# A change to a kernel

A Trainium2 kernel in Tile for eight cores. Each change is traced through the code before it is run; then its result is given, and at the end why.

## The inputs

From the reference program:

~~~python
kernel_name = 'mk_prb_d1_jaxref_r8_286d53'
~~~

The reference program's inputs, by name, type and shape, before any split over the cores:

~~~text
L0_attn_hidden_states: bfloat16 [2, 1024, 256]
L0_attn_Wq: bfloat16 [256, 2048]
L0_attn_Wk: bfloat16 [256, 512]
L0_attn_Wv: bfloat16 [256, 512]
L0_attn_Wo: bfloat16 [2048, 256]
L0_ffn_Wg: bfloat16 [256, 8]
L0_ffn_w1: bfloat16 [8, 256, 1024]
L0_ffn_w2: bfloat16 [8, 1024, 256]
~~~

## The kernel

This version passes the check below.

~~~python
import numpy as np
from concourse import mybir
import concourse.bass as bass
F32 = mybir.dt.float32
BF = mybir.dt.bfloat16
F16 = mybir.dt.float16
I32 = mybir.dt.int32
U32 = mybir.dt.uint32
AF = mybir.ActivationFunctionType
ALU = mybir.AluOpType
AX = mybir.AxisListType
GROUP = [list(range(8))]
EPS = 1e-5
def input_shard_spec():
    e8 = ("core_a", "core_b", "hbm")
    kv = ("core_b", "hbm")
    return {
        "L0_attn_Wq": (None, kv),
        "L0_attn_Wk": (None, kv),
        "L0_attn_Wv": (None, kv),
        "L0_attn_Wo": (kv, None),
        "L0_ffn_w1": (e8, None, None),
        "L0_ffn_w2": (e8, None, None),
    }
def _tables():
    d, n = 128, 1024
    inv = (1.0 / np.float32(10000.0) ** (np.arange(0, d, 2, dtype=np.float32) / np.float32(d))).astype(np.float32)
    f = np.arange(n, dtype=np.float32)[:, None] * inv[None, :]
    c, s = np.cos(f).T, np.sin(f).T
    cos = np.concatenate([c, c], 0).astype(np.float16)
    sin = np.concatenate([-s, s], 0).astype(np.float16)
    return cos, sin
def kernel(tc, ins, outs):
    nc = tc.nc
    x = ins["L0_attn_hidden_states"]
    xf = x.rearrange("b t d -> (b t) d")
    wq_d, wk_d, wv_d, wo_d = (ins["L0_attn_W" + s] for s in "qkvo")
    wg_d, w1_d, w2_d = ins["L0_ffn_Wg"], ins["L0_ffn_w1"], ins["L0_ffn_w2"]
    out = outs[0]
    cos_np, sin_np = _tables()
    cos_d = nc.inline_tensor(cos_np, name="rope_cos")
    sin_d = nc.inline_tensor(sin_np, name="rope_sin")
    pid_s = nc.sync.partition_id()
    pid_v = nc.vector.partition_id()
    nc.scalar.preload_act_table_set("natural_log_exp_and_others")
    with tc.sbuf_pool(name="sb", bufs=1) as sb, tc.sbuf_pool(name="wk", bufs=2) as wkp, \
         tc.psum_pool(name="ps", bufs=2) as ps, tc.tile_pool(name="dr", bufs=1, space=bass.MemoryType.DRAM) as dr:
        def psS():
            return ps.tile([128, 512], F32, name="S", tag="S", bufs=2)
        def psM(cols=512, dt=F32):
            return ps.tile([128, cols], dt, name="m", tag="m", bufs=2)
        def psG(cols=512, dt=F32):
            return ps.tile([128, cols], dt, name="g", tag="g", bufs=2)
        def psS16(cols, dt):
            return ps.tile([128, cols], dt, name="S", tag="S", bufs=2)
        def psY(cols=258, dt=F32):
            return ps.tile([128, cols], dt, name="y", tag="y", bufs=2)
        xb = sb.tile([128, 8, 256], BF, name="xb")
        xo = sb.tile([128, 2, 256], BF, name="xo")
        xbd = lambda g: xf[bass.ds((pid_s // 4) * 1024 + g * 512, 512), :].rearrange("(n p) d -> p n d", p=128)
        nc.sync.dma_start(out=xb[:, 0:4, :], in_=xbd(0))
        nc.sync.dma_start(out=xo[:], in_=xf[bass.ds(pid_s * 256, 256), :].rearrange("(n p) d -> p n d", p=128))
        nc.sync.dma_start(out=xb[:, 4:8, :], in_=xbd(1))
        wk = sb.tile([128, 2, 128], BF, name="wk")
        nc.scalar.dma_start(out=wk[:], in_=wk_d.rearrange("(k p) e -> p k e", p=128))
        wg = sb.tile([128, 2, 8], BF, name="wg")
        nc.scalar.dma_start(out=wg[:], in_=wg_d.rearrange("(k p) e -> p k e", p=128))
        wq = sb.tile([128, 2, 512], BF, name="wq")
        nc.sync.dma_start(out=wq[:], in_=wq_d.rearrange("(k p) e -> p k e", p=128))
        cos = sb.tile([128, 1024], F16, name="cos")
        sin = sb.tile([128, 1024], F16, name="sin")
        nc.sync.dma_start(out=cos[:], in_=cos_d[:])
        nc.sync.dma_start(out=sin[:], in_=sin_d[:])
        wv = sb.tile([128, 2, 128], BF, name="wv")
        nc.sync.dma_start(out=wv[:], in_=wv_d.rearrange("(k p) e -> p k e", p=128))
        w1 = sb.tile([128, 2, 1024], BF, name="w1")
        w2 = sb.tile([128, 8, 256], BF, name="w2")
        wo = sb.tile([128, 4, 256], BF, name="wo")
        xfin = sb.tile([128, 2, 256], BF, name="xfin")
        xt = x.rearrange("b (c s a) d -> s c a b d", c=8, s=8)
        def late_loads():
            for i in range(2):
                nc.sync.dma_start(out=moe_d[i * 1024:(i + 1) * 1024, :].rearrange("(p n) d -> p (n d)", p=128), in_=zero[:])
            nc.sync.dma_start(out=wo[:], in_=wo_d.rearrange("(k p) f -> p k f", p=128))
            nc.sync.dma_start(out=w1[:], in_=w1_d[0].rearrange("(k p) f -> p k f", p=128))
            nc.sync.dma_start(out=w2[:], in_=w2_d[0].rearrange("(k p) f -> p k f", p=128))
            for c in range(8):
                nc.sync.dma_start(out=xfin[c * 16:(c + 1) * 16], in_=xt[bass.ds(pid_s, 1), c].rearrange("s a b d -> (s a) b d"))
        epst = sb.tile([128, 1], F32, name="epst")
        nc.gpsimd.memset(epst[:], EPS)
        ident = sb.tile([128, 128], BF, name="ident")
        identh = sb.tile([128, 128], F16, name="identh")
        identf = sb.tile([128, 128], F32, name="identf")
        caus = sb.tile([128, 128], BF, name="caus")
        tri = sb.tile([128, 128], BF, name="tri")
        ones = sb.tile([128, 128], BF, name="ones")
        twos = sb.tile([128, 1], BF, name="twos")
        iota_r = sb.tile([128, 128], BF, name="iota_r")
        nc.gpsimd.memset(ones[:], 1.0)
        nc.gpsimd.memset(twos[:], 2.0)
        for t, op in ((ident, ALU.is_equal), (identh, ALU.is_equal), (identf, ALU.is_equal), (caus, ALU.is_ge), (tri, ALU.is_gt)):
            nc.gpsimd.affine_select(t[:], ones[:], pattern=[[1, 128]], compare_op=op, fill=0.0, base=0, channel_multiplier=-1)
        nc.gpsimd.iota(iota_r[:], pattern=[[1, 128]], base=0, channel_multiplier=0, allow_small_or_imprecise_dtypes=True)
        cst = sb.tile([128, 16, 6], BF, name="cst")
        lo_i = sb.tile([128, 3, 16], I32, name="lo_i")
        nc.gpsimd.memset(cst[:], 0.0)
        nc.gpsimd.iota(cst[:, :, 0], pattern=[[128, 16]], base=-4096, channel_multiplier=0, allow_small_or_imprecise_dtypes=True)
        nc.gpsimd.iota(cst[:, :, 1], pattern=[[1, 2], [32, 8]], base=0, channel_multiplier=0, allow_small_or_imprecise_dtypes=True)
        nc.gpsimd.iota(cst[:, :, 2], pattern=[[0, 16]], base=0, channel_multiplier=1, allow_small_or_imprecise_dtypes=True)
        nc.gpsimd.iota(lo_i[:, 0], pattern=[[0, 16]], base=0, channel_multiplier=1)
        nc.vector.tensor_single_scalar(lo_i[:, 1], lo_i[:, 0], 4, ALU.arith_shift_right)
        nc.vector.tensor_single_scalar(lo_i[:, 2], lo_i[:, 0], 15, ALU.bitwise_and)
        nc.vector.tensor_scalar(cst[:, :, 3], lo_i[:, 1], 256.0, -4096.0, ALU.mult, ALU.add)
        nc.vector.tensor_scalar(cst[:, :, 5], lo_i[:, 2], 2.0, None, ALU.mult)
        tieb = sb.tile([128, 8], F32, name="tieb")
        nc.gpsimd.iota(tieb[:], pattern=[[1, 8]], base=0, channel_multiplier=0, allow_small_or_imprecise_dtypes=True)
        iota5 = sb.tile([128, 5], BF, name="iota5")
        nc.gpsimd.iota(iota5[:], pattern=[[1, 5]], base=0, channel_multiplier=0, allow_small_or_imprecise_dtypes=True)
        zero = sb.tile([128, 2048], BF, name="zero")
        nc.gpsimd.memset(zero[:].bitcast(F32), 0.0)
        moe_d = dr.tile([2048, 256], BF, name="moe_d")
        xg = sb.tile([128, 5, 256], BF, name="xg")
        nc.gpsimd.memset(xg[:].bitcast(F32), 0.0)
        z16 = sb.tile([128, 16], F32, name="z16")
        nc.gpsimd.memset(z16[:], 0.0)
        vx = sb.tile([128, 8, 129], BF, name="vx")
        nc.gpsimd.memset(vx[:, :, 128:129], 2.0)
        def exchange(dst, src, stream, **pat):
            with tc.collective(replica_groups=GROUP, shared_outs=[dst], sems=1, stream=stream) as cc:
                n = cc.remote_dma_broadcast_einops(dst, src, remote_sem=cc.sems[0], **pat)
                return cc.wait_inc(cc.sems[0], n, acquire=[dst])
        def layer_stats(src, n, tag):
            st = sb.tile([128, n, 6], F32, name="st" + tag)
            mv = sb.tile([128, n, 2], F32, name="mv" + tag)
            for i in range(n):
                nc.vector.bn_stats(st[:, i, :], src[:, i, :])
            for i in range(n):
                nc.vector.bn_aggr(mv[:, i, :], st[:, i, :])
            rs = sb.tile([128, n], F32, name="rs" + tag)
            nc.scalar.activation(rs[:], mv[:, :, 1], AF.Ln, bias=epst[:])
            nc.scalar.activation(rs[:], rs[:], AF.Exp, scale=-0.5)
            return mv, rs
        def normalise(dst, src, mv, rs, n, tag):
            nb = sb.tile([128, n], F32, name="nb" + tag)
            nc.vector.scalar_tensor_tensor(nb[:], mv[:, :, 0], -1.0, rs[:], ALU.mult, ALU.mult)
            for i in range(n):
                if i % 3 == 1:
                    nc.scalar.activation(dst[:, i, :], src[:, i, :], AF.Identity, scale=rs[:, i:i + 1], bias=nb[:, i:i + 1])
                else:
                    nc.vector.tensor_scalar(dst[:, i, :], src[:, i, :], mv[:, i, 0:1], rs[:, i:i + 1], ALU.subtract, ALU.mult)
        def transpose_to(dst, src, t0, ntiles, evac, idt, dt, pst):
            for k in range(2):
                p = pst(1024, dt)
                for i in range(ntiles):
                    nc.tensor.transpose(p[:, i * 128:(i + 1) * 128], src[:, t0 + i, k * 128:(k + 1) * 128], idt[:])
                evac(dst[:, k, t0 * 128:(t0 + ntiles) * 128], p[:, 0:ntiles * 128])
        warm = psY(512)
        for i in range(11):
            nc.tensor.matmul(warm[:], lhsT=ident[:], rhs=ones[:].unsqueeze(1).broadcast_to([128, 4, 128]), start=True, stop=True)
        xn = sb.tile([128, 8, 256], F16, name="xn")
        xnT = sb.tile([128, 2, 1024], F16, name="xnT")
        ek = sb.tile([128, 1024], BF, name="ek")
        l1 = sb.tile([128, 1024], F32, name="l1", tag="l1")
        kb = sb.tile([128, 1024], F16, name="kb")
        ksw = sb.tile([128, 1024], F16, name="ksw")
        kw = sb.tile([128, 1024], F16, name="kw")
        krot = sb.tile([128, 1024], F16, name="krot")
        G = sb.tile([128, 8, 128], F32, name="G", tag="G")
        Gf = G[:].rearrange("p c t -> p (c t)")
        qrot = sb.tile([128, 8, 4, 128], F16, name="qrot")
        eq = sb.tile([128, 8, 4, 128], BF, name="eq")
        qt = sb.tile([128, 8, 4, 128], BF, name="qt")
        rzq = sb.tile([128, 8, 4], F32, name="rzq")
        rzk = sb.tile([128, 8], F32, name="rzk")
        vg = sb.tile([128, 8, 128], BF, name="vg")
        Gm = sb.tile([128, 8], F32, name="Gm")
        D = sb.tile([128, 8, 128], F32, name="D")
        Ep = sb.tile([128, 8, 128], BF, name="Ep")
        En = sb.tile([128, 8, 128], BF, name="En")
        Fd = sb.tile([128, 7], F32, name="Fd")
        Fc = sb.tile([128, 7], F32, name="Fc")
        kt = sb.tile([128, 1024], BF, name="kt")
        ktT = sb.tile([128, 8, 128], BF, name="ktT")
        v3 = lambda a: a.rearrange("p (c t) -> p c t", c=4)
        def proj(p, w, g):
            for k in range(2):
                nc.tensor.matmul(p[:], lhsT=w(k), rhs=xnT[:, k, g * 512:(g + 1) * 512], start=k == 0, stop=k == 1)
        def ln_group(g):
            mvb, rsb = layer_stats(xb[:, g * 4:g * 4 + 4], 4, "b%d" % g)
            normalise(xn[:, g * 4:g * 4 + 4], xb[:, g * 4:g * 4 + 4], mvb, rsb, 4, "b%d" % g)
            transpose_to(xnT, xn, g * 4, 4, nc.scalar.copy, identh, F16, psS16)
        def k_group(g):
            ts = slice(g * 512, (g + 1) * 512)
            kp = psY(512)
            proj(kp, lambda k: wk[:, k, :], g)
            nc.vector.tensor_copy(kb[:, ts], kp[:])
            nc.scalar.activation(ek[:, ts], kp[:], AF.Exp)
            nc.sync.dma_start(out=ksw[0:64, ts], in_=kb[64:128, ts])
            nc.sync.dma_start(out=ksw[64:128, ts], in_=kb[0:64, ts])
            nc.scalar.activation(l1[:, ts], ek[:, ts], AF.Ln, bias=1.0)
            nc.vector.tensor_tensor_scan(Gf[:, ts], kp[:], l1[:, ts], 0.0 if g == 0 else Gf[:, 511:512], ALU.add, ALU.subtract)
        def k_rope(g):
            ts = slice(g * 512, (g + 1) * 512)
            (nc.gpsimd if g else nc.vector).tensor_mul(kw[:, ts], kb[:, ts], cos[:, ts])
            nc.vector.tensor_mul(ksw[:, ts], ksw[:, ts], sin[:, ts])
            nc.vector.tensor_add(krot[:, ts], kw[:, ts], ksw[:, ts])
        qbt = {}
        def q_group(g):
            c4 = slice(g * 4, g * 4 + 4)
            ts = slice(g * 512, (g + 1) * 512)
            qbt[g] = qb = sb.tile([128, 4, 512], F16, name="qb%d" % g)
            for hp in range(2):
                qc = wkp.tile([128, 2, 512], F16, name="qc")
                qsw = wkp.tile([128, 2, 512], F16, name="qsw")
                hs = slice(hp * 2, hp * 2 + 2)
                for j in range(2):
                    h = hp * 2 + j
                    qp = psM()
                    proj(qp, lambda k: wq[:, k, h * 128:(h + 1) * 128], g)
                    nc.scalar.copy(qb[:, h, :], qp[:])
                nc.sync.dma_start(out=qsw[0:64], in_=qb[64:128, hs])
                nc.sync.dma_start(out=qsw[64:128], in_=qb[0:64, hs])
                cs2 = cos[:, ts].unsqueeze(1).broadcast_to([128, 2, 512])
                sn2 = sin[:, ts].unsqueeze(1).broadcast_to([128, 2, 512])
                nc.gpsimd.tensor_mul(qc[:], qb[:, hs], cs2)
                nc.vector.tensor_mul(qsw[:], qsw[:], sn2)
                qo = qrot[:, c4, hs, :].rearrange("p c h t -> p h c t")
                h4 = lambda a: a[:].rearrange("p h (c t) -> p h c t", c=4)
                nc.vector.tensor_add(qo, h4(qc), h4(qsw))
        def v_group(g):
            c4 = slice(g * 4, g * 4 + 4)
            vp = psG()
            for c in range(4):
                for k in range(2):
                    nc.tensor.matmul(vp[:, c * 128:(c + 1) * 128], lhsT=xnT[:, k, (g * 4 + c) * 128:(g * 4 + c + 1) * 128], rhs=wv[:, k, :], start=k == 0, stop=k == 1)
            nc.scalar.copy(vx[:, c4, 0:128], v3(vp[:]))
            zk = psG(4)
            for c in range(4):
                nc.tensor.matmul(zk[:, c:c + 1], lhsT=ek[:, (g * 4 + c) * 128:(g * 4 + c + 1) * 128], rhs=ones[:, 0:1], start=True, stop=True)
            nc.vector.reciprocal(rzk[:, c4], zk[:, 0:4])
            nc.gpsimd.tensor_mul(vg[:, c4], vx[:, c4, 0:128], rzk[:, c4].unsqueeze(2).broadcast_to([128, 4, 128]))
        def decay(g):
            c4 = slice(g * 4, g * 4 + 4)
            ts = slice(g * 512, (g + 1) * 512)
            nc.vector.tensor_copy(Gm[:, c4], G[:, c4, 63])
            nc.gpsimd.tensor_sub(D[:, c4], G[:, c4], Gm[:, c4].unsqueeze(2).broadcast_to([128, 4, 128]))
            nc.scalar.activation(En[:, c4], D[:, c4], AF.Exp, scale=-1.0 / 16)
            nc.scalar.activation(Ep[:, c4], D[:, c4], AF.Exp, scale=1.0 / 16)
            f = slice(0, 3) if g == 0 else slice(3, 7)
            f1 = slice(f.start + 1, f.stop + 1)
            nc.vector.tensor_sub(Fd[:, f], Gm[:, f1], Gm[:, f])
            nc.scalar.activation(Fc[:, f], Fd[:, f], AF.Exp, scale=1.0 / 16)
            nc.vector.tensor_mul(kt[:, ts], ek[:, ts], En[:, c4].rearrange("p c t -> p (c t)"))
            p = psG(512, BF)
            for c in range(4):
                nc.tensor.transpose(p[:, c * 128:(c + 1) * 128], kt[:, (g * 4 + c) * 128:(g * 4 + c + 1) * 128], ident[:])
            nc.scalar.copy(ktT[:, c4].rearrange("p c d -> p (c d)"), p[:])
        def q_features(g):
            c4 = slice(g * 4, g * 4 + 4)
            for h in range(4):
                nc.scalar.activation(eq[:, c4, h, :], v3(qbt[g][:, h, :]), AF.Exp)
            for c in range(g * 4, g * 4 + 4):
                nc.gpsimd.tensor_mul(qt[:, c], eq[:, c], Ep[:, c].unsqueeze(1).broadcast_to([128, 4, 128]))
            zq = psG(16)
            for c in range(4):
                for h in range(4):
                    nc.tensor.matmul(zq[:, c * 4 + h:c * 4 + h + 1], lhsT=eq[:, g * 4 + c, h, :], rhs=twos[:], start=True, stop=True)
            nc.vector.reciprocal(rzq[:, c4].rearrange("p c h -> p (c h)"), zq[:, 0:16])
        lgs = {}
        def logits():
            mvo, rso = layer_stats(xo, 2, "o")
            xoT = sb.tile([128, 2, 256], BF, name="xoT")
            transpose_to(xoT, xo, 0, 2, nc.vector.tensor_copy, ident, BF, psG)
            lg = psG(64)
            for n in range(2):
                for k in range(2):
                    nc.tensor.matmul(lg[:, n * 8:n * 8 + 8], lhsT=xoT[:, k, n * 128:(n + 1) * 128], rhs=wg[:, k, 0:8], start=k == 0, stop=k == 1)
            for k in range(2):
                nc.tensor.matmul(lg[:, 16:24], lhsT=ones[:], rhs=wg[:, k, 0:8], start=k == 0, stop=k == 1)
            lgm = sb.tile([128, 2, 8], F32, name="lgm")
            cs = sb.tile([128, 8], F32, name="cs")
            nc.vector.tensor_copy(cs[:], lg[:, 16:24])
            tmp8 = sb.tile([128, 2, 8], F32, name="tmp8")
            for n in range(2):
                nc.vector.scalar_tensor_tensor(tmp8[:, n, :], cs[:], mvo[:, n, 0:1], lg[:, n * 8:n * 8 + 8], ALU.mult, ALU.subtract)
                nc.vector.tensor_scalar(tmp8[:, n, :], tmp8[:, n, :], rso[:, n:n + 1], -1.0, ALU.mult, ALU.mult)
                nc.vector.scalar_tensor_tensor(lgm[:, n, :], tieb[:], -2.0 ** -22, tmp8[:, n, :], ALU.mult, ALU.add)
            lgT = sb.tile([16, 128], F32, name="lgT")
            pt = psG(128)
            nc.tensor.transpose(pt[0:16, :], lgm[:].rearrange("p n e -> p (n e)"), identf[:])
            nc.vector.tensor_copy(lgT[:], pt[0:16, :])
            lgs[0] = LGT = sb.tile([16, 8, 128], F32, name="LGT")
            exchange(LGT[:], lgT[:], "lg", repeat="R p t -> S p R t")
        idx = sb.tile([128, 10], U32, name="idx")
        def route():
            LGT = lgs[0]
            rp = psG(256)
            for r in range(8):
                nc.tensor.transpose(rp[:, r * 16:r * 16 + 16], LGT[:, r, :], identf[0:16, 0:16])
            LG = sb.tile([128, 16, 8], F32, name="LG")
            nc.vector.tensor_copy(LG[:].rearrange("p t e -> p (t e)"), rp[:, 0:128])
            m1 = sb.tile([128, 16], F32, name="m1")
            nc.vector.reduce_max(m1[:], LG[:], axis=AX.X)
            eqm = sb.tile([128, 16, 8], F32, name="eqm")
            nc.vector.tensor_tensor(eqm[:], LG[:], m1[:].unsqueeze(2).broadcast_to([128, 16, 8]), ALU.is_equal)
            L2 = sb.tile([128, 16, 8], F32, name="L2")
            nc.vector.scalar_tensor_tensor(L2[:], eqm[:], -1e30, LG[:], ALU.mult, ALU.add)
            m2 = sb.tile([128, 16], F32, name="m2")
            nc.vector.reduce_max(m2[:], L2[:], axis=AX.X)
            sel = sb.tile([128, 16], BF, name="sel")
            nc.vector.tensor_tensor(sel[:], LG[:, :, bass.ds(pid_v, 1)].rearrange("p t e -> p (t e)"), m2[:], ALU.is_ge)
            nc.tensor.matmul(rp[:, 128:144], lhsT=tri[:], rhs=sel[:], start=True, stop=True)
            nc.tensor.matmul(rp[:, 144:160], lhsT=ones[:], rhs=sel[:], start=True, stop=True)
            tot = sb.tile([128, 16], F32, name="tot")
            nc.vector.tensor_copy(tot[:], rp[:, 144:160])
            inc = sb.tile([128, 16], F32, name="inc")
            nc.vector.tensor_tensor_scan(inc[:], tot[:], z16[:], 4096.0, ALU.add, ALU.add)
            pos = sb.tile([128, 16], F32, name="pos")
            nc.vector.tensor_sub(pos[:], inc[:], tot[:])
            nc.vector.tensor_add(pos[:], pos[:], rp[:, 128:144])
            posi = sb.tile([128, 16], I32, name="posi")
            nc.vector.scalar_tensor_tensor(posi[:], sel[:], -4096.0, pos[:], ALU.mult, ALU.add)
            rgi = sb.tile([128, 2, 16], I32, name="rgi")
            nc.vector.tensor_single_scalar(rgi[:, 0], posi[:], 127, ALU.bitwise_and)
            nc.vector.tensor_single_scalar(rgi[:, 1], posi[:], 7, ALU.arith_shift_right)
            rg = sb.tile([128, 2, 16], F32, name="rg")
            nc.vector.tensor_copy(rg[:], rgi[:])
            gm = sb.tile([128, 16, 5], BF, name="gm")
            nc.vector.tensor_tensor(gm[:], iota5[:].unsqueeze(1).broadcast_to([128, 16, 5]),
                                    rg[:, 1].unsqueeze(2).broadcast_to([128, 16, 5]), ALU.is_equal)
            oh = sb.tile([128, 16, 128], BF, name="oh")
            for n in range(16):
                nc.vector.tensor_scalar(oh[:, n, :], iota_r[:], rg[:, 0, n:n + 1], None, ALU.is_equal)
            Rr = sb.tile([128, 16, 6, 5], BF, name="Rr")
            nc.vector.tensor_tensor(Rr[:], gm[:].unsqueeze(2).broadcast_to([128, 16, 6, 5]),
                                    cst[:].unsqueeze(3).broadcast_to([128, 16, 6, 5]), ALU.mult)
            ip = rp[:, 160:170]
            for n in range(16):
                for k in range(3):
                    nc.tensor.matmul(ip, lhsT=oh[:, n, :], rhs=Rr[:, n, 2 * k:2 * k + 2, :].rearrange("p a b -> p (a b)"), start=n == 0 and k == 0, stop=n == 15 and k == 2)
            nc.vector.tensor_scalar_add(idx[:], ip, 4096.0)
            for s in range(5):
                nc.gpsimd.indirect_dma_start(out=xg[:, s, :], out_offset=None, in_=xf, in_offset=bass.IndirectOffsetOnAxis(ap=idx[:, s:s + 1], axis=0), oob_is_err=False)
        part = sb.tile([128, 8, 256], BF, name="part")
        Sp = sb.tile([128, 8, 128], BF, name="Sp")
        gnt, ynt = {}, {}
        Tc = [None]
        def state(c):
            U = psG(128)
            nc.tensor.matmul(U[:], lhsT=ktT[:, c, :], rhs=vg[:, c, :], start=True, stop=True)
            T = wkp.tile([128, 128], F32, name="T")
            if c == 0:
                nc.vector.tensor_copy(T[:], U[:])
            else:
                nc.vector.scalar_tensor_tensor(T[:], Tc[0][:], Fc[:, c - 1:c], U[:], ALU.mult, ALU.add)
            Tc[0] = T
            nc.scalar.activation(Sp[:, c + 1], T[:], AF.Copy, scale=Fc[:, c:c + 1])
        def gla(c):
            qc = qt[:, c].rearrange("p h t -> p (h t)")
            a = psG()
            nc.tensor.matmul(a[:], lhsT=kt[:, c * 128:(c + 1) * 128], rhs=qc, start=True, stop=True)
            Am = wkp.tile([128, 4, 128], BF, name="Am")
            nc.vector.scalar_tensor_tensor(Am[:], a[:].rearrange("p (h t) -> p h t", h=4), rzk[:, c:c + 1], caus[:].unsqueeze(1).broadcast_to([128, 4, 128]), ALU.mult, ALU.mult)
            go = psG()
            for h in range(4):
                nc.tensor.matmul(go[:, h * 128:(h + 1) * 128], lhsT=Am[:, h, :], rhs=vx[:, c, 0:128], start=True, stop=c == 0)
                if c > 0:
                    nc.tensor.matmul(go[:, h * 128:(h + 1) * 128], lhsT=qt[:, c, h, :], rhs=Sp[:, c], start=False, stop=True)
            gnt[c] = gn = wkp.tile([128, 4, 128], BF, name="gn", bufs=4)
            nc.vector.tensor_mul(gn[:], go[:].rearrange("p (h d) -> p h d", h=4), rzq[:, c].unsqueeze(2).broadcast_to([128, 4, 128]))
        def soft(c):
            PT = wkp.tile([128, 8, 512], BF, name="PT")
            qr = qrot[:, c].rearrange("p h t -> p (h t)")
            for i in [c] + list(range(c)):
                s = psS()
                nc.tensor.matmul(s[:], lhsT=krot[:, i * 128:(i + 1) * 128], rhs=qr, start=True, stop=True)
                nc.scalar.activation(PT[:, i, :], s[:], AF.Exp, scale=128 ** -0.5)
                if i == c:
                    nc.gpsimd.affine_select(PT[:, c, :], PT[:, c, :], pattern=[[0, 4], [1, 128]], compare_op=ALU.is_ge, fill=0.0, base=0, channel_multiplier=-1)
            ynt[c] = yn = wkp.tile([128, 4, 128], BF, name="yn", bufs=3)
            for hp in range(2):
                y = psY()
                for j in range(2):
                    h = hp * 2 + j
                    order = [0, c] + list(range(1, c)) if c else [0]
                    for n, i in enumerate(order):
                        nc.tensor.matmul(y[:, j * 129:j * 129 + 129], lhsT=PT[:, i, h * 128:(h + 1) * 128], rhs=vx[:, i, :], start=n == 0, stop=n == c)
                y2 = y[:].rearrange("p (b d) -> p b d", b=2)
                rl = wkp.tile([128, 2], F32, name="rl")
                nc.vector.reciprocal(rl[:], y2[:, :, 128])
                nc.vector.tensor_mul(yn[:, hp * 2:hp * 2 + 2], y2[:, :, 0:128], rl[:].unsqueeze(2).broadcast_to([128, 2, 128]))
        def fin(c):
            o = psM()
            for h in range(4):
                nc.tensor.matmul(o[:, h * 128:(h + 1) * 128], lhsT=gnt[c][:, h, :], rhs=ident[:], start=True, stop=False)
                nc.tensor.matmul(o[:, h * 128:(h + 1) * 128], lhsT=ynt[c][:, h, :], rhs=ident[:], start=False, stop=True)
            oT = wkp.tile([128, 4, 128], BF, name="oT")
            nc.scalar.copy(oT[:].rearrange("p h t -> p (h t)"), o[:])
            w = psM(256)
            for h in range(4):
                nc.tensor.matmul(w[:], lhsT=oT[:, h, :], rhs=wo[:, h, :], start=h == 0, stop=h == 3)
            nc.scalar.copy(part[:, c, :], w[:])
        hT = sb.tile([128, 8, 640], BF, name="hT")
        def moe_in():
            mvg, rsg = layer_stats(xg, 5, "g")
            xgn = sb.tile([128, 5, 256], F16, name="xgn")
            normalise(xgn, xg, mvg, rsg, 5, "g")
            xgT = sb.tile([128, 2, 640], F16, name="xgT")
            transpose_to(xgT, xgn, 0, 5, nc.scalar.copy, identh, F16, psM)
            gl = psM(40)
            for s in range(5):
                for k in range(2):
                    nc.tensor.matmul(gl[:, s * 8:s * 8 + 8], lhsT=xgT[:, k, s * 128:(s + 1) * 128], rhs=wg[:, k, 0:8], start=k == 0, stop=k == 1)
            gl3 = gl[:, 0:40].rearrange("p (s e) -> p s e", s=5)
            gx = sb.tile([128, 5], F32, name="gx")
            nc.vector.reduce_max(gx[:], gl3, axis=AX.X)
            ge = sb.tile([128, 5, 8], F32, name="ge")
            nc.vector.tensor_sub(ge[:], gl3, gx[:].unsqueeze(2).broadcast_to([128, 5, 8]))
            nc.scalar.activation(ge[:], ge[:], AF.Exp)
            gs = sb.tile([128, 5], F32, name="gs")
            nc.vector.reduce_sum(gs[:], ge[:], axis=AX.X)
            nc.vector.reciprocal(gs[:], gs[:])
            gate = sb.tile([128, 5], F32, name="gate")
            nc.vector.tensor_mul(gate[:], gs[:], ge[:, :, bass.ds(pid_v, 1)].rearrange("p s e -> p (s e)"))
            return xgT, gate
        def moe_up(xgT, f):
            for j in range(2):
                s = psM(320)
                for k in range(2):
                    nc.tensor.matmul(s[:], lhsT=w1[:, k, f * 128:(f + 1) * 128], rhs=xgT[:, k, j * 320:(j + 1) * 320], start=k == 0, stop=k == 1)
                h2 = hT[:, f, j * 320:(j + 1) * 320]
                if j == 0:
                    nc.vector.tensor_scalar_max(h2, s[:], 0.0)
                else:
                    nc.scalar.activation(h2, s[:], AF.Relu)
        eo = sb.tile([128, 5, 256], BF, name="eo")
        scat = []
        def moe_down(gate, s):
            e = psM(256)
            for f in range(8):
                nc.tensor.matmul(e[:], lhsT=hT[:, f, s * 128:(s + 1) * 128], rhs=w2[:, f, :], start=f == 0, stop=f == 7)
            nc.scalar.activation(eo[:, s, :], e[:], AF.Copy, scale=gate[:, s:s + 1])
            d = nc.gpsimd.indirect_dma_start(out=moe_d[:, :], out_offset=bass.IndirectOffsetOnAxis(ap=idx[:, 5 + s:6 + s], axis=0), in_=eo[:, s, :], in_offset=None, oob_is_err=False)
            for b in scat:
                tc.declare_no_dep(d.ins, b.ins, reason="distinct rows")
            scat.append(d)
        mo = sb.tile([128, 8, 512], BF, name="mo")
        pin = sb.tile([128, 8, 256], BF, name="pin", tag="G")
        t4 = sb.tile([128, 4, 512], BF, name="t4", tag="l1")
        acc = sb.tile([128, 512], BF, name="acc")
        f2 = sb.tile([128, 2, 2, 256], BF, name="f2")
        res = sb.tile([128, 512], BF, name="res")
        fint = sb.tile([128, 8, 512], BF, name="fint")
        def send(c0, n):
            r = slice(c0 * 16, (c0 + n) * 16)
            exchange(pin[r], part[:, c0:c0 + n, :], "part%d" % c0, rearrange="R (S a) c f -> S (c a) R f")
        def moe_sum():
            nc.vector.tensor_add(t4[:], mo[:, 0:4], mo[:, 4:8])
            nc.vector.tensor_add(t4[:, 0:2], t4[:, 0:2], t4[:, 2:4])
            nc.vector.tensor_add(t4[:, 0], t4[:, 0], t4[:, 1])
            nc.vector.tensor_add(acc[:], t4[:, 0], xfin[:].rearrange("p b d -> p (b d)"))
        def finish(c0, n):
            r = slice(c0 * 16, (c0 + n) * 16)
            p4 = pin[r].rearrange("p (b j) f -> p b j f", b=2)
            nc.vector.tensor_add(f2[r], p4[:, :, 0:2], p4[:, :, 2:4])
            nc.vector.tensor_add(f2[r, :, 0], f2[r, :, 0], f2[r, :, 1])
            nc.vector.tensor_add(res[r].rearrange("p (b f) -> p b f", b=2), acc[r].rearrange("p (b f) -> p b f", b=2), f2[r, :, 0])
            fv = fint[:, c0:c0 + n, :]
            exchange(fv, res[r], "res%d" % c0, repeat="R (c a) f -> S (R a) c f", sizes=dict(c=n))
            for b in range(2):
                o5 = out[b].rearrange("(c p) d -> p c d", p=128)
                (nc.sync if b == 0 else nc.scalar).dma_start(out=o5[:, c0:c0 + n, :], in_=fv[:, :, b * 256:(b + 1) * 256])
        ln_group(0)
        k_group(0)
        q_group(0)
        logits()
        ln_group(1)
        k_group(1)
        k_rope(0)
        with tc.high_priority():
            route()
        q_group(1)
        k_rope(1)
        v_group(0)
        soft(0)
        late_loads()
        decay(0)
        q_features(0)
        soft(1)
        v_group(1)
        decay(1)
        state(0)
        gla(0)
        state(1)
        gla(1)
        soft(2)
        fin(0)
        with tc.high_priority():
            xgT, gate = moe_in()
        state(2)
        gla(2)
        soft(3)
        fin(1)
        for f in range(8):
            moe_up(xgT, f)
        q_features(1)
        state(3)
        gla(3)
        fin(2)
        state(4)
        soft(4)
        fin(3)
        send(0, 4)
        for s in range(5):
            moe_down(gate, s)
        exchange(mo[:], moe_d[:, :].rearrange("(s p b) d -> s p (b d)", s=8, b=2), "moe", rearrange="R S p f -> S p R f")
        state(5)
        gla(4)
        state(6)
        soft(5)
        gla(5)
        fin(4)
        gla(6)
        soft(6)
        fin(5)
        send(4, 2)
        moe_sum()
        finish(0, 4)
        gla(7)
        soft(7)
        fin(6)
        fin(7)
        send(6, 2)
        finish(4, 2)
        finish(6, 2)
~~~

## The check

Each version is built for the chip and then run in the instruction-level simulator with its race detector on. The run must end, and the outputs must be finite and agree with the reference within bounds. A version can fail by a data race, a semaphore race, a deadlock, NaN or inf, wrong values, a read of memory that it has not written, or a refusal by the build. The simulator fills memory that was never written with NaN and refuses most reads of bytes that still belong to an earlier tile. Tile gives a tile its slot at its first write; tiles of one tag take their slots in the order in which the code first writes them, while other ready work may be reordered; a deadlock over slots is found when the kernel is built.

## Change 1, to the kernel above

~~~diff
--- before.py
+++ after.py
@@ -140,11 +140,11 @@
             nc.scalar.activation(rs[:], mv[:, :, 1], AF.Ln, bias=epst[:])
             nc.scalar.activation(rs[:], rs[:], AF.Exp, scale=-0.5)
             return mv, rs
-        def normalise(dst, src, mv, rs, n, tag):
+        def normalise(dst, src, mv, rs, n, tag, on_act):
             nb = sb.tile([128, n], F32, name="nb" + tag)
             nc.vector.scalar_tensor_tensor(nb[:], mv[:, :, 0], -1.0, rs[:], ALU.mult, ALU.mult)
             for i in range(n):
-                if i % 3 == 1:
+                if i in on_act:
                     nc.scalar.activation(dst[:, i, :], src[:, i, :], AF.Identity, scale=rs[:, i:i + 1], bias=nb[:, i:i + 1])
                 else:
                     nc.vector.tensor_scalar(dst[:, i, :], src[:, i, :], mv[:, i, 0:1], rs[:, i:i + 1], ALU.subtract, ALU.mult)
@@ -187,7 +187,7 @@
                 nc.tensor.matmul(p[:], lhsT=w(k), rhs=xnT[:, k, g * 512:(g + 1) * 512], start=k == 0, stop=k == 1)
         def ln_group(g):
             mvb, rsb = layer_stats(xb[:, g * 4:g * 4 + 4], 4, "b%d" % g)
-            normalise(xn[:, g * 4:g * 4 + 4], xb[:, g * 4:g * 4 + 4], mvb, rsb, 4, "b%d" % g)
+            normalise(xn[:, g * 4:g * 4 + 4], xb[:, g * 4:g * 4 + 4], mvb, rsb, 4, "b%d" % g, () if g else (1,))
             transpose_to(xnT, xn, g * 4, 4, nc.scalar.copy, identh, F16, psS16)
         def k_group(g):
             ts = slice(g * 512, (g + 1) * 512)
@@ -215,7 +215,7 @@
                 hs = slice(hp * 2, hp * 2 + 2)
                 for j in range(2):
                     h = hp * 2 + j
-                    qp = psM()
+                    qp = psS() if hp else psM()
                     proj(qp, lambda k: wq[:, k, h * 128:(h + 1) * 128], g)
                     nc.scalar.copy(qb[:, h, :], qp[:])
                 nc.sync.dma_start(out=qsw[0:64], in_=qb[64:128, hs])
@@ -234,44 +234,44 @@
                 for k in range(2):
                     nc.tensor.matmul(vp[:, c * 128:(c + 1) * 128], lhsT=xnT[:, k, (g * 4 + c) * 128:(g * 4 + c + 1) * 128], rhs=wv[:, k, :], start=k == 0, stop=k == 1)
             nc.scalar.copy(vx[:, c4, 0:128], v3(vp[:]))
-            zk = psG(4)
-            for c in range(4):
-                nc.tensor.matmul(zk[:, c:c + 1], lhsT=ek[:, (g * 4 + c) * 128:(g * 4 + c + 1) * 128], rhs=ones[:, 0:1], start=True, stop=True)
-            nc.vector.reciprocal(rzk[:, c4], zk[:, 0:4])
-            nc.gpsimd.tensor_mul(vg[:, c4], vx[:, c4, 0:128], rzk[:, c4].unsqueeze(2).broadcast_to([128, 4, 128]))
-        def decay(g):
+        def features(g):
             c4 = slice(g * 4, g * 4 + 4)
             ts = slice(g * 512, (g + 1) * 512)
+            mp = psG(512)
+            for c in range(4):
+                nc.tensor.matmul(mp[:, 256 + c:257 + c], lhsT=ek[:, (g * 4 + c) * 128:(g * 4 + c + 1) * 128], rhs=ones[:, 0:1], start=True, stop=True)
+            nc.vector.reciprocal(rzk[:, c4], mp[:, 256:260])
+            nc.gpsimd.tensor_mul(vg[:, c4], vx[:, c4, 0:128], rzk[:, c4].unsqueeze(2).broadcast_to([128, 4, 128]))
             nc.vector.tensor_copy(Gm[:, c4], G[:, c4, 63])
             nc.gpsimd.tensor_sub(D[:, c4], G[:, c4], Gm[:, c4].unsqueeze(2).broadcast_to([128, 4, 128]))
             nc.scalar.activation(En[:, c4], D[:, c4], AF.Exp, scale=-1.0 / 16)
+            nc.vector.tensor_mul(kt[:, ts], ek[:, ts], En[:, c4].rearrange("p c t -> p (c t)"))
+            p = mp[:, 0:256].bitcast(BF)
+            for c in range(4):
+                nc.tensor.transpose(p[:, c * 128:(c + 1) * 128], kt[:, (g * 4 + c) * 128:(g * 4 + c + 1) * 128], ident[:])
+            nc.scalar.copy(ktT[:, c4].rearrange("p c d -> p (c d)"), p)
             nc.scalar.activation(Ep[:, c4], D[:, c4], AF.Exp, scale=1.0 / 16)
+            for h in range(4):
+                nc.scalar.activation(eq[:, c4, h, :], v3(qbt[g][:, h, :]), AF.Exp)
             f = slice(0, 3) if g == 0 else slice(3, 7)
             f1 = slice(f.start + 1, f.stop + 1)
             nc.vector.tensor_sub(Fd[:, f], Gm[:, f1], Gm[:, f])
             nc.scalar.activation(Fc[:, f], Fd[:, f], AF.Exp, scale=1.0 / 16)
-            nc.vector.tensor_mul(kt[:, ts], ek[:, ts], En[:, c4].rearrange("p c t -> p (c t)"))
-            p = psG(512, BF)
             for c in range(4):
-                nc.tensor.transpose(p[:, c * 128:(c + 1) * 128], kt[:, (g * 4 + c) * 128:(g * 4 + c + 1) * 128], ident[:])
-            nc.scalar.copy(ktT[:, c4].rearrange("p c d -> p (c d)"), p[:])
-        def q_features(g):
-            c4 = slice(g * 4, g * 4 + 4)
-            for h in range(4):
-                nc.scalar.activation(eq[:, c4, h, :], v3(qbt[g][:, h, :]), AF.Exp)
-            for c in range(g * 4, g * 4 + 4):
-                nc.gpsimd.tensor_mul(qt[:, c], eq[:, c], Ep[:, c].unsqueeze(1).broadcast_to([128, 4, 128]))
-            zq = psG(16)
-            for c in range(4):
+                nc.gpsimd.tensor_mul(qt[:, g * 4 + c], eq[:, g * 4 + c], Ep[:, g * 4 + c].unsqueeze(1).broadcast_to([128, 4, 128]))
                 for h in range(4):
-                    nc.tensor.matmul(zq[:, c * 4 + h:c * 4 + h + 1], lhsT=eq[:, g * 4 + c, h, :], rhs=twos[:], start=True, stop=True)
-            nc.vector.reciprocal(rzq[:, c4].rearrange("p c h -> p (c h)"), zq[:, 0:16])
+                    nc.tensor.matmul(mp[:, 260 + c * 4 + h:261 + c * 4 + h], lhsT=eq[:, g * 4 + c, h, :], rhs=twos[:], start=True, stop=True)
+            nc.vector.reciprocal(rzq[:, c4].rearrange("p c h -> p (c h)"), mp[:, 260:276])
         lgs = {}
         def logits():
             mvo, rso = layer_stats(xo, 2, "o")
             xoT = sb.tile([128, 2, 256], BF, name="xoT")
-            transpose_to(xoT, xo, 0, 2, nc.vector.tensor_copy, ident, BF, psG)
-            lg = psG(64)
+            p = psG(512, BF)
+            for k in range(2):
+                for n in range(2):
+                    nc.tensor.transpose(p[:, k * 256 + n * 128:k * 256 + n * 128 + 128], xo[:, n, k * 128:(k + 1) * 128], ident[:])
+            nc.vector.tensor_copy(xoT[:].rearrange("p k t -> p (k t)"), p[:])
+            lg = psG(256)
             for n in range(2):
                 for k in range(2):
                     nc.tensor.matmul(lg[:, n * 8:n * 8 + 8], lhsT=xoT[:, k, n * 128:(n + 1) * 128], rhs=wg[:, k, 0:8], start=k == 0, stop=k == 1)
@@ -286,7 +286,7 @@
                 nc.vector.tensor_scalar(tmp8[:, n, :], tmp8[:, n, :], rso[:, n:n + 1], -1.0, ALU.mult, ALU.mult)
                 nc.vector.scalar_tensor_tensor(lgm[:, n, :], tieb[:], -2.0 ** -22, tmp8[:, n, :], ALU.mult, ALU.add)
             lgT = sb.tile([16, 128], F32, name="lgT")
-            pt = psG(128)
+            pt = lg[:, 128:256]
             nc.tensor.transpose(pt[0:16, :], lgm[:].rearrange("p n e -> p (n e)"), identf[:])
             nc.vector.tensor_copy(lgT[:], pt[0:16, :])
             lgs[0] = LGT = sb.tile([16, 8, 128], F32, name="LGT")
@@ -294,7 +294,7 @@
         idx = sb.tile([128, 10], U32, name="idx")
         def route():
             LGT = lgs[0]
-            rp = psG(256)
+            rp = psM(256)
             for r in range(8):
                 nc.tensor.transpose(rp[:, r * 16:r * 16 + 16], LGT[:, r, :], identf[0:16, 0:16])
             LG = sb.tile([128, 16, 8], F32, name="LG")
@@ -345,16 +345,20 @@
         Sp = sb.tile([128, 8, 128], BF, name="Sp")
         gnt, ynt = {}, {}
         Tc = [None]
-        def state(c):
-            U = psG(128)
-            nc.tensor.matmul(U[:], lhsT=ktT[:, c, :], rhs=vg[:, c, :], start=True, stop=True)
-            T = wkp.tile([128, 128], F32, name="T")
-            if c == 0:
-                nc.vector.tensor_copy(T[:], U[:])
-            else:
-                nc.vector.scalar_tensor_tensor(T[:], Tc[0][:], Fc[:, c - 1:c], U[:], ALU.mult, ALU.add)
-            Tc[0] = T
-            nc.scalar.activation(Sp[:, c + 1], T[:], AF.Copy, scale=Fc[:, c:c + 1])
+        def states(g):
+            U = psG()
+            n = 4 if g == 0 else 3
+            for c in range(n):
+                nc.tensor.matmul(U[:, c * 128:(c + 1) * 128], lhsT=ktT[:, g * 4 + c, :], rhs=vg[:, g * 4 + c, :], start=True, stop=True)
+            for c in range(g * 4, g * 4 + n):
+                u = U[:, (c % 4) * 128:(c % 4 + 1) * 128]
+                T = wkp.tile([128, 128], F32, name="T")
+                if c == 0:
+                    nc.vector.tensor_copy(T[:], u)
+                else:
+                    nc.vector.scalar_tensor_tensor(T[:], Tc[0][:], Fc[:, c - 1:c], u, ALU.mult, ALU.add)
+                Tc[0] = T
+                nc.scalar.activation(Sp[:, c + 1], T[:], AF.Copy, scale=Fc[:, c:c + 1])
         def gla(c):
             qc = qt[:, c].rearrange("p h t -> p (h t)")
             a = psG()
@@ -404,7 +408,7 @@
         def moe_in():
             mvg, rsg = layer_stats(xg, 5, "g")
             xgn = sb.tile([128, 5, 256], F16, name="xgn")
-            normalise(xgn, xg, mvg, rsg, 5, "g")
+            normalise(xgn, xg, mvg, rsg, 5, "g", (1, 4))
             xgT = sb.tile([128, 2, 640], F16, name="xgT")
             transpose_to(xgT, xgn, 0, 5, nc.scalar.copy, identh, F16, psM)
             gl = psM(40)
@@ -477,46 +481,39 @@
         ln_group(1)
         k_group(1)
         k_rope(0)
+        q_group(1)
         with tc.high_priority():
             route()
-        q_group(1)
-        k_rope(1)
         v_group(0)
         soft(0)
+        k_rope(1)
         late_loads()
-        decay(0)
-        q_features(0)
+        features(0)
         soft(1)
+        states(0)
+        gla(0)
+        soft(2)
+        gla(1)
+        fin(0)
         v_group(1)
-        decay(1)
-        state(0)
-        gla(0)
-        state(1)
-        gla(1)
-        soft(2)
-        fin(0)
+        gla(2)
+        fin(1)
+        soft(3)
+        gla(3)
+        fin(2)
+        features(1)
         with tc.high_priority():
             xgT, gate = moe_in()
-        state(2)
-        gla(2)
-        soft(3)
-        fin(1)
+        soft(4)
+        states(1)
+        fin(3)
         for f in range(8):
             moe_up(xgT, f)
-        q_features(1)
-        state(3)
-        gla(3)
-        fin(2)
-        state(4)
-        soft(4)
-        fin(3)
         send(0, 4)
+        gla(4)
         for s in range(5):
             moe_down(gate, s)
         exchange(mo[:], moe_d[:, :].rearrange("(s p b) d -> s p (b d)", s=8, b=2), "moe", rearrange="R S p f -> S p R f")
-        state(5)
-        gla(4)
-        state(6)
         soft(5)
         gla(5)
         fin(4)
~~~

### Trace

1. The hunks, in the diff's order.
 - `normalise` takes `on_act`. It chooses ScalarE or VectorE per row of `dst`.
 - `ln_group` passes `()` for g=1 and `(1,)` for g=0.
 - `q_group` takes `psS()` for hp=1 (tag S) and `psM()` for hp=0 (tag m).
 - `decay`, `q_features` and the tail of `v_group` merge into `features(g)`, with one PSUM tile `mp` (tag g): columns 0:256 as BF, 256:260 for zk, 260:276 for zq.
 - `logits` uses `p` of 512 BF and `lg = psG(256)`, with `pt = lg[:, 128:256]`.
 - `route` takes `rp` from `psM`.
 - `state(c)` becomes `states(g)`, with one `U` bank. It touches `T`, `Fc`, `Sp`.
 - `moe_in` passes `(1, 4)`.
 - The main order changes: `states(0)` follows `features(0)`, `features(1)` comes after `gla(3)`, and `states(1)` follows `soft(4)`.

2. `normalise`. For g=0, n=4, the old test `i % 3 == 1` selects only i=1, and `(1,)` does the same. For `moe_in`, n=5, it selects 1 and 4, and so does `(1, 4)`. For g=1 every row goes through `tensor_scalar(... ALU.subtract, ALU.mult)`, which computes (x − mean)·rs, the same value as the ScalarE form. `nb` is then written and not read, which harms nothing. Closed.

3. `q_group`, tag S. First writes run: two transposes of `ln_group(0)`, two `qp` of `q_group(0)`, two transposes of `ln_group(1)`, two `qp` of `q_group(1)`, then `soft(0)`. Each `qp` is read by `nc.scalar.copy(qb[:, h, :], qp[:])` and released. `[128, 512]` F32 is 2 KiB, one bank. The four tags with two buffers each still fill exactly eight banks. Closed.

4. `logits`. `p` is 512 BF = 1 KiB. Its offsets `k * 256 + n * 128` are 0, 128, 256, 384, which match `xoT[...]` flattened as "p k t". In `lg`, columns 0:24 are used, and 128:256 later take the fp32 transpose. Could that transpose destroy the logits? It clears only has_written bits, and it reads `lgm`, which depends on the vector reads of `lg`. No accumulation follows in that bank. Closed.

5. `features`, the shared bank. The zk matmuls write columns 256..259, the reciprocal reads `mp[:, 256:260]`, the transposes write bytes 0:1024 (four times 128 BF), and zq writes 260 + c·4 + h, from 260 to 275, read as `mp[:, 260:276]`. Can a transpose's clearing of bits lose a sum? The Trainium skill's PSUM page says that clearing touches bits and not data, and every zk and zq group is a single matmul with `start=True`. Nothing open is lost. Transposes cover aligned even runs of 128, so each BF lands at its own address. Input and output of the transpose are both BF. PE writes and ScalarE/VectorE reads in this bank belong to one tile, so they are ordered by Tile's bank tracking. Closed.

6. `features`, the inputs. `features(0)` reads `vx[:, 0:4]` (from `v_group(0)`), `ek`, `G` (from `k_group(0)`) and `qbt[0]`, all earlier in the code. `features(1)` reads `vx[:, 4:8]` after `v_group(1)`. For g=0, `f = slice(0, 3)`, so `Fc[:, 0:3]` is written, from Gm 0..3. For g=1, `f = slice(3, 7)`, so `Fc[:, 3:7]` is written. `Fc[:, 3]` needs Gm[4], which exists only after `features(1)`.

7. `states(0)` by hand. n = 4, so c runs over 0, 1, 2, 3.
 - c=0: `T = u`; `Sp[:, 1]` uses `Fc[:, 0:1]`, written.
 - c=1: T uses `Fc[:, 0:1]`; `Sp[:, 2]` uses `Fc[:, 1:2]`, written.
 - c=2: T uses `Fc[:, 1:2]`; `Sp[:, 3]` uses `Fc[:, 2:3]`, written.
 - c=3: T uses `Fc[:, 2:3]`, written; `nc.scalar.activation(Sp[:, c + 1], T[:], AF.Copy, scale=Fc[:, c:c + 1])` uses `Fc[:, 3:4]`.
 Who has written `Fc[:, 3]` by then?

8. The order now reads `features(0)`, `soft(1)`, `states(0)`, `gla(0)`, `soft(2)`, `gla(1)`, `fin(0)`, `v_group(1)`, `gla(2)`, `fin(1)`, `soft(3)`, `gla(3)`, `fin(2)`, `features(1)`. The sole other write of `Fc` is in `features(1)`, far later. The old order put `decay(1)` before `state(0)`, so column 3 was ready. Could the scheduler move the write ahead? No: in trace order the read precedes the write, so the dependency is write-after-read and holds the write back. `Fc` is its own `sb` tile with no shared tag, so no earlier tile owned those bytes. They were never written and hold the simulator's NaN fill.

9. Where it goes. If the read were let through, `Sp[:, 4]` would become T·NaN. `gla(4)` reads it in `rhs=Sp[:, c]`, then `gnt[4]`, `fin(4)`, `part[:, 4]` and the outputs. `features(1)` writes `Fc[:, 3]` too late to mend `Sp[:, 4]`, which nothing rewrites.

10. `states(1)`. c = 4, 5, 6 with `U` columns 0, 1, 2 of 128. c=4 uses `Fc[:, 3:4]` for T, by now written, and `Sp[:, 5..7]` use Fc 4..6. This part is sound.

11. Slots. Tag m: `q_group(1)` gives two, then `rp`, then `fin(0)`. `rp` is held until `idx`, and `route` waits only on the `lg` exchange issued in `logits`; the second slot stays usable, and `rp` needs no later m tile. Tag g: `states(0)` holds `U` while `a` takes the second slot, and `go` needs only the release of `a`, since its first matmul reads `Am`, which the last read of `a` makes. `gn` has four buffers and `yn` three: soft 0, 1, 2, then `fin(0)` before `soft(3)`, and `fin(1)` before it as well. No cycle.

12. Other moved reads. `soft(1..3)` read krot chunks below 4, from `k_rope(0)`; `soft(4)` follows `k_rope(1)`. `pin` shares tag "G" with `G`, whose last reader is in `features(1)`, before `send(0, 4)`. `gla(4)` follows `states(1)` and `features(1)`. These close.

13. Weighing. No build refusal, slot cycle or race shows in the changed lines. One fault is certain on every schedule: the c=3 trip of `states(0)` reads `Fc[:, 3:4]` before any instruction writes it. The read of unwritten bytes is the first event, and NaN in `Sp[:, 4]` and the outputs would be its consequence, so the forecast is a failure as an uninitialised read, with a NaN report as the alternative name of the same fault.

Verdict before the run: it reads memory that it has not written, or goes out of bounds (chance of passing: 3 in 100).

### Result

The version read memory that it had not written, or went out of bounds.

~~~text
concourse.bass_interp.WorkerFailure: Worker process crashed during simulation: 1 (exit code 1), 2 (exit code 1), 3 (exit code 1), 4 (exit code 1), 5 (exit code 1), 6 (exit code 1), 7 (exit code 1), 8 (exit code 1)
Worker 1 raised RuntimeError: Attempt to read data for sbuf tensor Fc_205 (id: 55) accessed memory that's uninitialized
(The other workers' errors are in this exception's `raised`, and on stderr.)
~~~

## Trying a fix

Steps 7 and 8 found it: `Fc_205` in worker 1's message is `Fc`, whose unwritten column 3 is the scale for `Sp[:, 4]` in `states(0)`. `features(0)` can supply it; `G[:, 4, 63]` is ready since `k_group(1)`, so the new order can stay.

~~~diff
--- before.py
+++ after.py
@@ -243,5 +243,6 @@
             nc.vector.reciprocal(rzk[:, c4], mp[:, 256:260])
             nc.gpsimd.tensor_mul(vg[:, c4], vx[:, c4, 0:128], rzk[:, c4].unsqueeze(2).broadcast_to([128, 4, 128]))
-            nc.vector.tensor_copy(Gm[:, c4], G[:, c4, 63])
+            m = slice(0, 5) if g == 0 else slice(5, 8)
+            nc.vector.tensor_copy(Gm[:, m], G[:, m, 63])
             nc.gpsimd.tensor_sub(D[:, c4], G[:, c4], Gm[:, c4].unsqueeze(2).broadcast_to([128, 4, 128]))
             nc.scalar.activation(En[:, c4], D[:, c4], AF.Exp, scale=-1.0 / 16)
@@ -254,5 +255,5 @@
             for h in range(4):
                 nc.scalar.activation(eq[:, c4, h, :], v3(qbt[g][:, h, :]), AF.Exp)
-            f = slice(0, 3) if g == 0 else slice(3, 7)
+            f = slice(0, 4) if g == 0 else slice(4, 7)
             f1 = slice(f.start + 1, f.stop + 1)
             nc.vector.tensor_sub(Fd[:, f], Gm[:, f1], Gm[:, f])
~~~

`features(0)` now fills `Gm` 0 to 4 and `Fc` 0 to 3, all that `states(0)` reads; `features(1)` fills `Gm` 5 to 7 and `Fc` 4 to 6, for `states(1)`. No tile is added. The new dependency points back to `k_group(1)`, earlier in the code, and neither it nor what it needs waits for a slot whose tile is last used in or after `features(0)`, so no slot cycle arises. The remaining risk is a fault in the shared `mp` bank or the later exchanges that the early stop hid. Chance of passing: 89 in 100.

The patched version passed the check.

The run confirms that `states(0)` now finds all it reads written, and that no fault the early stop could hide shows in the simulator; the patched version was not run on a chip. The patch cures the fault and keeps the change's order. It gives up a little freedom: the `Gm` copy in `features(0)` now also waits for the scan of `k_group(1)`. Column 3 could instead be computed on its own before `states(0)`.

## Why change 1 failed

The rule that decides the case is that an activation's scale operand may not be read before the first write of its bytes; it comes from the stated check. Before the change `decay(1)` stood ahead of `state(0)` in the code, so every column of the decay factors had its write ahead of the reads of it in the state chain.

The fault is real on a chip too (not run): `Sp[:, 4]` would be scaled by leftover SBUF bytes, and `gla(4)` would use it.

The trace in hindsight. The forecast was right, by the real cause. Steps 7 and 8 decided it, and they hold. The result settles that the unwritten read is reported before any NaN in an output. The patched version settles for the simulator the shared bank of step 5, the slots of step 11 and the moved reads of step 12, since it keeps all three.

To carry over. When per-chunk calls are gathered into groups and one group moves ahead of a later producer, run the group's last trip and check every index that it reads, here c-1 and c of `Fc`, against the columns the earlier producer has filled.
